# A change to a kernel

A Trainium2 kernel in Tile. Each change is traced through the code before it is run; then its result is given, and at the end why.

## The kernel

This version passes the check below.

~~~python
from contextlib import ExitStack
import concourse.bass as bass
import concourse.tile as tile
from concourse.ap import dram_disjoint_views
from concourse import mybir
from concourse.masks import make_identity
from concourse._compat import with_exitstack
F32 = mybir.dt.float32
U32 = mybir.dt.uint32
BF16 = mybir.dt.bfloat16
AF = mybir.ActivationFunctionType
ALU = mybir.AluOpType
AX = mybir.AxisListType
PSUM = bass.MemoryType.PSUM
DRAM = bass.MemoryType.DRAM
P = 128
TOPK = 4
PER = P - 2
BIG = float(2**23)
@with_exitstack
def kernel_body(
    ctx: ExitStack,
    tc: tile.TileContext,
    x: bass.AP,
    adjT: bass.AP,
    l0_w1: bass.AP,
    l0_b1: bass.AP,
    l0_w2: bass.AP,
    l0_b2: bass.AP,
    l1_w: bass.AP,
    l1_a: bass.AP,
    l2_ws: bass.AP,
    l2_wn: bass.AP,
    l3_k: bass.AP,
    l3_b: bass.AP,
    out: bass.AP,
):
    nc = tc.nc
    N, D = x.shape
    assert D == P
    T = -(-N // P)
    TAIL = N - (T - 1) * P
    KBS = [(k0, min(512, N - k0)) for k0 in range(0, N, 512)]
    NKB = len(KBS)
    GROUPS = [(t, min(t + 4, T)) for t in range(0, T, 4)]
    L0_RES = 5
    TAIL_RES = 6
    def width(t):
        return TAIL if t == T - 1 else P
    def cols(t):
        return slice(t * P, t * P + width(t))
    consts = ctx.enter_context(tc.tile_pool(name="consts", bufs=1))
    keep = ctx.enter_context(tc.tile_pool(name="keep", bufs=1))
    small = ctx.enter_context(tc.tile_pool(name="small", bufs=2))
    lay = ctx.enter_context(tc.tile_pool(name="lay", bufs=1))
    big = ctx.enter_context(tc.tile_pool(name="big", bufs=4))
    dram = ctx.enter_context(tc.tile_pool(name="dram", bufs=1, space=DRAM))
    ps_s = ctx.enter_context(tc.tile_pool(name="ps_s", bufs=2, space=PSUM))
    ps_a = ctx.enter_context(tc.tile_pool(name="ps_a", bufs=1, space=PSUM))
    ident = consts.tile([P, P], F32, name="ident")
    make_identity(nc, ident)
    ones = consts.tile([P, P], F32, name="ones")
    nc.vector.memset(ones, 1.0)
    ln_eps = consts.tile([P, 1], F32, name="ln_eps")
    nc.vector.memset(ln_eps, 1e-5)
    d2_eps = consts.tile([P, 1], F32, name="d2_eps")
    nc.vector.memset(d2_eps, 1e-10)
    xs = keep.tile([P, T, D], F32, name="xs")
    nc.vector.memset(xs[:, T - 1, :], 0.0)
    nc.scalar.dma_start(xs[:, : T - 1, :], x[: (T - 1) * P, :].rearrange("(t p) f -> p t f", p=P))
    nc.scalar.dma_start(xs[:TAIL, T - 1, :], x[(T - 1) * P :, :])
    def load_w(name, w):
        t = consts.tile([P, P], F32, name=name)
        nc.scalar.dma_start(t, w)
        return t
    def load_b(name, b):
        t = consts.tile([P, P], F32, name=name)
        nc.scalar.dma_start(t, bass.AP(tensor=b.tensor, offset=b.offset, ap=[[0, P], [1, P]]))
        return t
    w1, w2 = load_w("w1", l0_w1), load_w("w2", l0_w2)
    wg = load_w("wg", l1_w)
    ws, wn = load_w("ws", l2_ws), load_w("wn", l2_wn)
    w3 = load_w("w3", l3_k)
    b1, b2, b3 = load_b("b1", l0_b1), load_b("b2", l0_b2), load_b("b3", l3_b)
    a_nat = consts.tile([P, 2], F32, name="a_nat")
    with nc.allow_non_contiguous_dma(reason="256 elements"):
        nc.scalar.dma_start(
            a_nat, bass.AP(tensor=l1_a.tensor, offset=l1_a.offset, ap=[[1, P], [P, 2]])
        )
    ident_b = consts.tile([P, P], BF16, name="ident_b")
    nc.vector.tensor_copy(ident_b, ident)
    ones_b = consts.tile([P, P], BF16, name="ones_b")
    nc.vector.memset(ones_b, 1.0)
    node_id = consts.tile([P, T], F32, name="node_id")
    nc.gpsimd.iota(node_id, [[P, T]], base=0, channel_multiplier=1, allow_small_or_imprecise_dtypes=True)
    behind = consts.tile([P, T], F32, name="behind")
    nc.gpsimd.iota(behind[:, : T - 1], [[-P, T - 1]], base=N - P, channel_multiplier=0, allow_small_or_imprecise_dtypes=True)
    nc.vector.memset(behind[:, T - 1 :], 0.0)
    starts = consts.tile([P, T - 1], F32, name="starts")
    nc.gpsimd.iota(starts, [[PER, T - 1]], base=PER, channel_multiplier=0, allow_small_or_imprecise_dtypes=True)
    forty = consts.tile([P, 1], F32, name="forty")
    nc.vector.memset(forty, 40.0)
    zero = consts.tile([P, 2 * T], F32, name="zero")
    nc.vector.memset(zero, 0.0)
    tri = consts.tile([P, P], BF16, name="tri")
    nc.gpsimd.affine_select(
        out=tri, in_=ones_b, pattern=[[-1, P]], compare_op=ALU.is_ge, fill=0.0, base=0, channel_multiplier=1
    )
    pick = ident[:, 0:2]
    one_b = ones_b[:, 0:1]
    order_d = dram.tile([P * T, 2], F32, name="order_d")
    nowhere = consts.tile([P, T, 2], F32, name="nowhere")
    nc.vector.memset(nowhere[:, :, 0:1], 1e6)
    nc.vector.memset(nowhere[:, :, 1:2], -1e5)
    nc.scalar.dma_start(order_d.rearrange("(p t) c -> p t c", t=T), nowhere)
    LAST = -(-(N - (T - 1) * PER + 3) // 16) * 16
    HALF = KBS[NKB // 2][0]
    table = dram.tile([P * (T - 1) + LAST, N + 1], F32, name="table")
    turn = [0]
    def evacuate(dst, src):
        turn[0] ^= 1
        if turn[0]:
            nc.vector.tensor_copy(dst, src)
        else:
            nc.scalar.copy(dst, src)
    def pin(ins):
        return tc.keep_in_program_order(ins)
    def acc(b):
        return ps_a.tile([P, 512], F32, name=f"acc{b}")
    def span(g):
        return slice(GROUPS[g][0] * P, min(GROUPS[g][1] * P, N))
    def layernorm_relu(dst, g):
        t0, t1 = GROUPS[g]
        n = t1 - t0
        st = small.tile([P, 4, 6], F32, name="ln_st")
        mv = small.tile([P, 4, 2], F32, name="ln_mv")
        rs = small.tile([P, 4], F32, name="ln_rs")
        for t in range(t0, t1):
            nc.vector.bn_stats(st[:, t - t0, :], xs[:, t, :])
            nc.vector.bn_aggr(mv[:, t - t0, :], st[:, t - t0, :])
        root = nc.scalar.activation(rs[:, :n], mv[:, :n, 1], AF.Sqrt, bias=ln_eps)
        nc.vector.reciprocal(rs[:, :n], rs[:, :n])
        nm = small.tile([P, 4], F32, name="ln_nm")
        nc.vector.scalar_tensor_tensor(
            nm[:, :n], mv[:, :n, 0], -1.0, rs[:, :n], op0=ALU.mult, op1=ALU.mult
        )
        for t in range(t0, t1):
            o = t - t0
            nc.scalar.activation(
                dst[:, t, :],
                xs[:, t, :],
                AF.Relu,
                scale=rs[:, o : o + 1],
                bias=nm[:, o : o + 1],
            )
        return root
    def scale_nodes(dst, src, v, t0, t1):
        nc.vector.tensor_tensor(
            dst[:, t0:t1, :],
            src[:, t0:t1, :],
            v[:, t0:t1, None].to_broadcast([P, t1 - t0, D]),
            ALU.mult,
        )
    def inv_sqrt(name, v):
        r = small.tile([P, T], F32, name=name + "_s")
        nc.scalar.activation(r, v, AF.Sqrt)
        d = keep.tile([P, T], F32, name=name)
        nc.vector.reciprocal(d, r)
        return d
    def transposed(dst, src, g, copy=evacuate):
        t0, t1 = GROUPS[g]
        p = ps_s.tile([P, 512], F32, name="ps")
        for t in range(t0, t1):
            o = (t - t0) * P
            nc.tensor.transpose(
                p[:, o : o + width(t)], src[: width(t), t, :], ident[: width(t), : width(t)]
            )
        copy(dst[:, span(g)], p[:, : span(g).stop - span(g).start])
    def node_product(srcT, w, g, use, behind=False):
        t0, t1 = GROUPS[g]
        p = ps_s.tile([P, 4, P], F32, name="ps")
        for t in range(t0, t1):
            if w is None:
                nc.tensor.transpose(p[: width(t), t - t0, :], srcT[:, cols(t)], ident)
            else:
                mm = nc.tensor.matmul(
                    p[: width(t), t - t0, :], srcT[:, cols(t)], w, start=True, stop=True
                )
                if behind and t == t0:
                    pin(mm)
        for t in range(t0, t1):
            use(t, p[: width(t), t - t0, :])
    resident = {}
    pools = {}
    def chunk(i):
        if i in resident:
            return resident[i]
        if i >= T - pools["n"]:
            c = resident[i] = pools["res"].tile([P, N + 1], F32, name=f"res{i}")
        else:
            c = big.tile([P, N + 1], F32, name="chunk", tag="big")
        pin(nc.sync.dma_start(c[: width(i), :N], adjT[i * P : i * P + width(i), :]))
        return c
    def aggregate(y, done, more=None, kept=0):
        out = [acc(b) for b in range(NKB)]
        last = T - pools["n"]
        def product(i, b):
            k0, n = KBS[b]
            w = width(i)
            nc.tensor.matmul(
                out[b][:, :n],
                y[:w, i, :],
                chunk(i)[:w, k0 : k0 + n],
                start=(i == 0),
                stop=(i == T - 1),
            )
        for i in range(last):
            if more is not None:
                more(i)
            resident[i] = chunk(i)
            for b in range(NKB):
                product(i, b)
            if i < last - kept:
                del resident[i]
            if i % 2 and last + i // 2 < T:
                chunk(last + i // 2)
        if more is not None:
            for i in range(last, T):
                more(i)
        for b in range(NKB):
            for i in range(last, T):
                product(i, b)
            if b:
                done(b - 1, out)
        done(NKB - 1, out)
    NG = len(GROUPS)
    degs = keep.tile([P, T], F32, name="degs")
    nc.vector.memset(degs, 1.0)
    rows_open = ExitStack()
    res_rows = rows_open.enter_context(tc.tile_pool(name="rows", bufs=1))
    pools.update(res=res_rows, n=L0_RES)
    l0 = ExitStack()
    res = l0.enter_context(tc.tile_pool(name="l0_res", bufs=1))
    sums = [ps_s.tile([P, 512], F32, name="ps") for _ in range(2)]
    h0 = lay.tile([P, T, D], F32, name="h0", tag="Z")
    h0T = lay.tile([P, N], F32, name="h0T", tag="T")
    y1 = lay.tile([P, T, D], F32, name="y1", tag="Y")
    hw2 = lay.tile([P, T, D], F32, name="hw2", tag="H")
    nc.vector.memset(y1[:, T - 1, :], 0.0)
    nc.vector.memset(hw2[:, T - 1, :], 0.0)
    def weighted(g, part):
        t0, t1 = GROUPS[g]
        if part == 0:
            p = acc(g % 2)
            for t in range(t0, t1):
                o = (t - t0) * P
                mm = nc.tensor.transpose(
                    p[:, o : o + width(t)], h0[: width(t), t, :], ident[: width(t), : width(t)]
                )
                if t == t0:
                    pin(mm)
            nc.scalar.copy(h0T[:, span(g)], p[:, : span(g).stop - span(g).start])
            return
        dst, w = ((y1, w1), (hw2, w2))[part - 1]
        p = acc(2 * part + g % 2)
        for t in range(t0, t1):
            o = (t - t0) * P
            mm = nc.tensor.matmul(
                p[: width(t), o : o + P], h0T[:, cols(t)], w, start=True, stop=True
            )
            if t == t0:
                pin(mm)
        for a, e, n in ((t0, min(t1, T - 1), P), (max(t0, T - 1), t1, TAIL)):
            if a < e:
                (nc.scalar.copy, nc.vector.tensor_copy)[part - 1](
                    dst[:n, a:e, :],
                    p[:n, (a - t0) * P : (e - t0) * P].rearrange("p (t f) -> p t f", f=P),
                )
    for g in range(NG):
        layernorm_relu(h0, g)
    for i in range(T):
        c = chunk(i)
        w = width(i)
        if 3 <= i < 3 + 3 * NG:
            weighted((i - 3) // 3, i % 3)
        for b, (k0, n) in enumerate(KBS):
            g = 32 * (b % 4)
            nc.tensor.matmul(
                sums[b // 4][g : g + 32, :n],
                ones[:w, :32],
                c[:w, k0 : k0 + n],
                start=(i == 0),
                stop=(i == T - 1),
            )
    sum_rows = lay.tile([P, 1024], F32, name="sum_rows", tag="U")
    for half, p0, p1 in ((0, 0, 128), (1, 0, 32 * (NKB - 5)), (1, 32 * (NKB - 5), 32 * (NKB - 4))):
        n = KBS[4 * half + p0 // 32][1]
        evacuate(sum_rows[p0:p1, 512 * half : 512 * half + n], sums[half][p0:p1, :n])
    pd = [acc(j) for j in range(4)]
    for b, (t0, t1) in enumerate(GROUPS):
        j = b % 4
        for t in range(t0, t1):
            o = 512 * (b // 4) + P * (t % 4)
            nc.tensor.matmul(
                pd[j][: width(t), t : t + 1],
                sum_rows[32 * j : 32 * j + 1, o : o + width(t)],
                ones[32 * j : 32 * j + 1, :1],
                start=True,
                stop=True,
            )
    for b, (t0, t1) in enumerate(GROUPS):
        e = min(t1, T - 1)
        evacuate(degs[:, t0:e], pd[b % 4][:, t0:e])
    evacuate(degs[:TAIL, T - 1 :], pd[(NG - 1) % 4][:TAIL, T - 1 : T])
    dinv = inv_sqrt("dinv", degs)
    nc.gpsimd.tensor_tensor(xs, xs, b2[:, None, :].to_broadcast([P, T, D]), ALU.add)
    for t0, t1 in GROUPS:
        scale_nodes(y1, y1, dinv, t0, t1)
    uT = lay.tile([P, N], F32, name="u1T", tag="U")
    z = lay.tile([P, T, D], F32, name="z", tag="Z")
    zT = lay.tile([P, N], F32, name="zT", tag="T")
    sq = keep.tile([P, T, 1], F32, name="sq")
    parts = res.tile([P, T, 3], BF16, name="parts")
    rest = res.tile([P, T, 2], F32, name="rest")
    sq_rows = res.tile([3, N], BF16, name="sq_rows")
    nc.vector.memset(z[:, T - 1, :], 0.0)
    def make_z(t, p):
        w = width(t)
        nc.vector.scalar_tensor_tensor(
            z[:w, t, :], p, dinv[:w, t : t + 1], b1[:w, :], op0=ALU.mult, op1=ALU.add
        )
    def to_z(g, s1):
        t0, t1 = GROUPS[g]
        k0, n = KBS[g]
        evacuate(uT[:, k0 : k0 + n], s1[g][:, :n])
        node_product(uT, None, g, make_z)
        zv = z[:, t0:t1, :]
        nc.vector.scalar_tensor_tensor(zv, zv, 0.1, zv, op0=ALU.mult, op1=ALU.max)
        for t in range(t0, t1):
            junk = small.tile([P, D], F32, name="junk")
            nc.scalar.activation(junk, z[:, t, :], AF.Square, accum_out=sq[:, t, :])
        transposed(zT, z, g)
        r0, r1, r2 = sq[:, t0:t1, :], rest[:, t0:t1, 0:1], rest[:, t0:t1, 1:2]
        b0, b1_, b2_ = (parts[:, t0:t1, c : c + 1] for c in range(3))
        nc.vector.tensor_scalar(b0, r0, -0.5, None, op0=ALU.mult)
        nc.vector.scalar_tensor_tensor(r1, r0, -0.5, b0, op0=ALU.mult, op1=ALU.subtract)
        nc.vector.tensor_copy(b1_, r1)
        nc.vector.tensor_tensor(r2, r1, b1_, ALU.subtract)
        nc.vector.tensor_copy(b2_, r2)
        p = ps_s.tile([P, 512], F32, name="ps")
        for t in range(t0, t1):
            o = (t - t0) * P
            w = width(t)
            nc.tensor.matmul(
                p[:3, o : o + w], parts[:w, t, :], ident_b[:w, :w], start=True, stop=True
            )
        evacuate(sq_rows[:, span(g)], p[:3, : span(g).stop - span(g).start])
    aggregate(y1, to_z)
    wgT = consts.tile([P, P], F32, name="wgT")
    wga = consts.tile([P, 2], F32, name="wga")
    rep = consts.tile([P, P], F32, name="rep")
    wrow = consts.tile([P, P], F32, name="wrow")
    p = ps_s.tile([P, 512], F32, name="ps")
    pin(nc.tensor.transpose(p[:, :P], wg, ident))
    nc.vector.tensor_copy(wgT, p[:, :P])
    p = ps_s.tile([P, 512], F32, name="ps")
    nc.tensor.matmul(p[:, :2], wgT, a_nat, start=True, stop=True)
    nc.vector.tensor_copy(wga, p[:, :2])
    nc.vector.tensor_scalar(rep, ones, wga[:, 1:2], None, op0=ALU.mult)
    nc.tensor.matmul(
        p[:, P : 2 * P], wga[:, 1:2].to_broadcast([P, P]), ident, start=True, stop=True
    )
    nc.vector.tensor_copy(wrow, p[:, P : 2 * P])
    top_v = res.tile([P, T, 8], F32, name="top_v")
    top_i = res.tile([P, T, 8], U32, name="top_i")
    strips = []
    nc.vector.memset(top_v[:, T - 1, :], 0.0)
    for t in range(T):
        w = width(t)
        s = big.tile([P, N + 1], F32, name="strip", tag="big")[:, :N]
        zz = [acc(b) for b in range(NKB)]
        for b, (k0, n) in enumerate(KBS):
            mm = nc.tensor.matmul(
                zz[b][:w, :n], zT[:, cols(t)], zT[:, k0 : k0 + n], start=True, stop=False
            )
            if t == 1 and b == 0:
                pin(mm)
        for b, (k0, n) in enumerate(KBS):
            nc.tensor.matmul(
                zz[b][:w, :n], ones_b[:3, :w], sq_rows[:, k0 : k0 + n], start=False, stop=True
            )
            nc.scalar.copy(s[:w, k0 : k0 + n], zz[b][:w, :n])
        strips.append(s)
        nc.vector.max(top_v[:w, t, :], s[:w, :])
        if t < T - 2:
            nc.vector.max_index(top_i[:w, t, :], top_v[:w, t, :], s[:w, :])
    near_u = res.tile([P, T, TOPK], U32, name="near_u")
    near_t = small.tile([P, T, TOPK], U32, name="near_t")
    def row_numbers(w, t0, t1):
        i, q, u = (v[:w, t0:t1, :TOPK] for v in (top_i, near_t, near_u))
        nc.vector.tensor_scalar(q, i, 7, None, op0=ALU.logical_shift_right)
        nc.vector.tensor_scalar(u, i, 127, None, op0=ALU.bitwise_and)
        nc.vector.scalar_tensor_tensor(u, u, float(T), q, op0=ALU.mult, op1=ALU.add)
    def find_last(t):
        w = width(t)
        pin(nc.vector.max_index(top_i[:w, t, :], top_v[:w, t, :], strips[t][:w, :]))
    sim = res.tile([P, T, TOPK], F32, name="sim")
    pin(
        nc.vector.scalar_tensor_tensor(
            sim, top_v[:, :, :TOPK], -2.0, sq.to_broadcast([P, T, TOPK]), op0=ALU.mult, op1=ALU.add
        )
    )
    pin(nc.vector.tensor_scalar(sim, sim, 0.0, None, op0=ALU.max))
    nc.scalar.activation(sim, sim, AF.Sqrt, bias=d2_eps)
    nc.scalar.activation(sim, sim, AF.Exp, scale=-0.5)
    find_last(T - 2)
    row_numbers(P, 0, T - 1)
    deg2 = small.tile([P, T, 1], F32, name="deg2")
    pin(nc.vector.tensor_reduce(deg2, sim, AX.X, ALU.add))
    deg2s = small.tile([P, T], F32, name="deg2s")
    pin(nc.vector.tensor_tensor(deg2s, deg2[:, :, 0], degs, ALU.add))
    dinv2 = inv_sqrt("dinv2", deg2s)
    y2 = lay.tile([P, T, D], F32, name="y2", tag="Y")
    ydr = dram.tile([P * T, D], F32, name="ydr")
    for i in range(2):
        resident[i] = chunk(i)
    for t0, t1 in ((0, T // 2), (T // 2, T)):
        for t in range(t0, t1):
            if t % 2:
                nc.scalar.mul(y2[:, t, :], hw2[:, t, :], dinv2[:, t : t + 1])
            else:
                nc.vector.tensor_scalar(
                    y2[:, t, :], hw2[:, t, :], dinv2[:, t : t + 1], None, op0=ALU.mult
                )
        pin(
            nc.sync.dma_start(
                ydr.rearrange("(p t) f -> p t f", t=T)[:, t0:t1, :], y2[:, t0:t1, :]
            )
        )
    find_last(T - 1)
    row_numbers(TAIL, T - 1, T)
    simd = res.tile([P, T, TOPK], F32, name="simd")
    nc.vector.tensor_tensor(
        simd, sim, dinv2[:, :, None].to_broadcast([P, T, TOPK]), ALU.mult
    )
    def add_near(t, late=False):
        w = width(t)
        for k in range(TOPK):
            g = res.tile([P, D], F32, name="gath", bufs=24)
            nc.gpsimd.indirect_dma_start(
                out=g[:w, :],
                out_offset=None,
                in_=ydr[:, :],
                in_offset=bass.IndirectOffsetOnAxis(ap=near_u[:w, t, k : k + 1], axis=0),
            )
            term = nc.vector.scalar_tensor_tensor(
                xs[:w, t, :],
                g[:w, :],
                simd[:w, t, k : k + 1],
                xs[:w, t, :],
                op0=ALU.mult,
                op1=ALU.add,
            )
            if late and k == 0:
                pin(term)
    def vec(name, n=T, dt=F32):
        return keep.tile([P, n], dt, name=name)
    u2T = lay.tile([P, N], F32, name="u2T", tag="U")
    h1 = lay.tile([P, T, D], F32, name="h1", tag="H")
    hT = lay.tile([P, N], F32, name="h1T", tag="T")
    row_all = lay.tile([P, N], F32, name="row_all", tag="Z")
    r_nat, c_nat = vec("r_nat"), vec("c_nat")
    nc.vector.memset(r_nat[:, T - 1 :], -1e30)
    nc.vector.memset(c_nat[:, T - 1 :], -1e30)
    def add_l0(t, p):
        w = width(t)
        nc.vector.scalar_tensor_tensor(
            xs[:w, t, :], p, dinv2[:w, t : t + 1], xs[:w, t, :], op0=ALU.mult, op1=ALU.add
        )
    def to_x1(g, s2):
        k0, n = KBS[g]
        nc.scalar.copy(u2T[:, k0 : k0 + n], s2[g][:, :n])
        node_product(u2T, None, g, add_l0)
    own = keep.tile([P, T, P], BF16, name="own")
    r_ps = []
    def terms(g):
        t0, t1 = GROUPS[g]
        k0, n = KBS[g]
        if not r_ps:
            r_ps.append(acc(0))
        transposed(hT, h1, g, nc.scalar.copy)
        p = ps_s.tile([P, 512], F32, name="ps")
        nc.tensor.matmul(p[:, :n], rep, hT[:, k0 : k0 + n], start=True, stop=True)
        nc.scalar.copy(row_all[:, k0 : k0 + n], p[:, :n])
        for t in range(t0, t1):
            nc.tensor.transpose(
                r_ps[0][: width(t), t : t + 1], row_all[:1, cols(t)], ident[:1, :1]
            )
        nc.vector.tensor_copy(r_nat[:, t0:t1], r_ps[0][:, t0:t1])
    def last_terms(g):
        t0, t1 = GROUPS[g]
        k0, n = KBS[g]
        prod = res.tile([P, 4, D], F32, name="prod")
        nc.vector.tensor_tensor(
            prod[:, : t1 - t0, :],
            h1[:, t0:t1, :],
            wrow[:, None, :].to_broadcast([P, t1 - t0, D]),
            ALU.mult,
        )
        e = min(t1, T - 1)
        nc.vector.tensor_reduce(r_nat[:, t0:e], prod[:, : e - t0, :], AX.X, ALU.add)
        if e < t1:
            nc.vector.tensor_reduce(
                r_nat[:TAIL, e:t1], prod[:TAIL, e - t0 : t1 - t0, :], AX.X, ALU.add
            )
        p = ps_s.tile([P, 512], F32, name="ps")
        for t in range(t0, t1):
            w = width(t)
            o = (t - t0) * P
            nc.tensor.transpose(
                p[:, o : o + w], r_nat[:w, t : t + 1].to_broadcast([w, P]), ident[:w, :w]
            )
        return nc.scalar.copy(row_all[:, k0 : k0 + n], p[:, :n])
    c_ps = []
    def column_terms(g):
        if not c_ps:
            c_ps.append(acc(1))
        for t in range(*GROUPS[g]):
            pin(
                nc.tensor.matmul(
                    c_ps[0][: width(t), t : t + 1], hT[:, cols(t)], wga[:, 0:1], start=True, stop=True
                )
            )
    def own_tiles(g, pool):
        t0, t1 = GROUPS[g]
        for c0, c1, w in ((t0, min(t1, T - 1), P), (max(t0, T - 1), t1, TAIL)):
            n = c1 - c0
            if n <= 0:
                continue
            rows_ = row_all[:w, c0 * P : c0 * P + n * w].rearrange("p (t f) -> p t f", f=w)
            mine = r_nat[:w, c0:c1, None].to_broadcast([w, n, w])
            eq = pool.tile([P, 4, P], BF16, name="eq", tag="spare")[:w, :n, :w]
            pin(nc.vector.tensor_tensor(eq, rows_, mine, ALU.is_equal))
            nc.vector.tensor_tensor(
                eq, eq, tri[:w, None, :w].to_broadcast([w, n, w]), ALU.mult
            )
            o = own[:w, c0:c1, :w]
            nc.vector.tensor_tensor(o, rows_, mine, ALU.is_le)
            nc.vector.tensor_tensor(o, o, eq, ALU.subtract)
    late = {0: (15,), 1: (16,), 2: (17,), 3: (18, 19), 4: ()}
    def done_l0(g, s2):
        to_x1(g, s2)
        if g < NG - 1:
            layernorm_relu(h1, g)
            for t in late[g]:
                add_near(t, late=True)
        if 1 <= g < NG - 1:
            terms(g - 1)
        if g == NG - 1:
            last_terms(g - 1)
        if g > 2:
            column_terms(g - 3)
        if g in (2, 3):
            own_tiles(g - 2, res)
    for t in range(15):
        add_near(t)
    aggregate(y2, done_l0, kept=4)
    transposed(hT, h1, NG - 2, nc.scalar.copy)
    column_terms(NG - 3)
    for t in range(GROUPS[-1][0], T):
        add_near(t, late=True)
    layernorm_relu(h1, NG - 1)
    last_row = last_terms(NG - 1)
    transposed(hT, h1, NG - 1, nc.scalar.copy)
    column_terms(NG - 2)
    with tc.issue_after(last_row.ins):
        tables = nc.scalar.preload_act_table_set("natural_log_exp_and_others")
    l0.close()
    l1 = ExitStack()
    flags = l1.enter_context(tc.tile_pool(name="l1_flags", bufs=3))
    spare = l1.enter_context(tc.tile_pool(name="l1_spare", bufs=1))
    row_turn = [0]
    def rowtile(name):
        i = row_turn[0]
        row_turn[0] = (i + 1) % L0_RES
        return res_rows.tile([P, N + 1], F32, name=name, tag=f"res{T - L0_RES + i}")
    cnt, cn = (acc(2), acc(3)), (acc(4), acc(5))
    def node_max(name, v, p):
        hi = small.tile([P, 1], F32, name="hi_n")
        nc.vector.tensor_reduce(hi, v, AX.X, ALU.max)
        nc.tensor.matmul(p, hi.to_broadcast([P, P]), ident, start=True, stop=True)
        top = vec(name, 1)
        nc.vector.tensor_reduce(top, p, AX.X, ALU.max)
        return top
    rmax = node_max("rmax", r_nat, r_ps[0][:, 256:384])
    r_n = vec("r_n")
    nc.vector.tensor_scalar(r_n, r_nat, rmax, None, op0=ALU.subtract)
    w_n = vec("w_n")
    with tc.issue_after(tables.ins):
        nc.scalar.activation(w_n, r_n, AF.Exp, scale=0.01)
    pay = keep.tile([P, T, 2], F32, name="pay")
    nc.vector.tensor_copy(pay[:, :, 0], node_id)
    nc.vector.tensor_copy(pay[:, :, 1], r_n)
    later = vec("later")
    nc.vector.memset(later[:, T - 1 :], 0.0)
    to_u = vec("to_u", dt=U32)
    seen = lay.tile([P, N], BF16, name="seen", tag="H")
    apart = dram_disjoint_views(order_d[:, :], T)
    tot = [ps_s.tile([P, 512], F32, name="ps") for _ in range(2)]
    QUARTER = N // 4
    SPLIT = QUARTER // 2
    assert N % 4 == 0
    def place(t):
        w = width(t)
        rt = r_nat[:w, t : t + 1]
        a, e = t * P, t * P + w
        def count(mask, c0, c1, first):
            b = c0 // 512
            g = 32 * (b % 4)
            nc.tensor.matmul(
                cnt[b // 4][g : g + 32, c0 - 512 * b : c1 - 512 * b],
                ones_b[:w, :32],
                mask,
                start=(t == 0 and first),
                stop=(c1 == e and c1 in (512 * b + 512, N)),
            )
        count(own[:w, t, :w], a, e, True)
        if e < N:
            mk = flags.tile([P, N], BF16, name="mask")
            if t in (2, 6):
                nc.vector.tensor_scalar(
                    mk[:w, e:],
                    row_all[:w, e:],
                    rt,
                    0.0,
                    op0=ALU.is_le,
                    op1=ALU.add,
                    accum_out=later[:w, t : t + 1],
                )
            else:
                nc.vector.tensor_scalar(mk[:w, e:], row_all[:w, e:], rt, None, op0=ALU.is_le)
                nc.scalar.activation(
                    seen[:w, e:], mk[:w, e:], AF.Copy, accum_out=later[:w, t : t + 1]
                )
            for b, (k0, n) in enumerate(KBS):
                c0, c1 = max(e, k0), k0 + n
                if c0 < c1:
                    count(mk[:w, c0:c1], c0, c1, k0 > a)
    def places_of(b):
        t0, t1 = GROUPS[b]
        n = KBS[b][1]
        g = 32 * (b % 4)
        mine = spare.tile([P, 512], F32, name="mine", bufs=2)
        nc.vector.tensor_copy(mine[g : g + 1, :n], cnt[b // 4][g : g + 1, :n])
        for t in range(t0, t1):
            w = width(t)
            o = (t - t0) * P
            nc.tensor.matmul(
                cn[b % 2][:w, t : t + 1],
                mine[g : g + 1, o : o + w],
                ones[g : g + 1, :1],
                start=True,
                stop=True,
            )
        nc.vector.tensor_tensor(
            later[:, t0:t1], behind[:, t0:t1], later[:, t0:t1], ALU.subtract
        )
        for c0, c1, w in ((t0, min(t1, T - 1), P), (max(t0, T - 1), t1, TAIL)):
            if c0 < c1:
                nc.vector.tensor_tensor(
                    to_u[:w, c0:c1], cn[b % 2][:w, c0:c1], later[:w, c0:c1], ALU.add
                )
        for t in range(t0, t1):
            w = width(t)
            nc.gpsimd.indirect_dma_start(
                out=apart[t],
                out_offset=bass.IndirectOffsetOnAxis(ap=to_u[:w, t : t + 1], axis=0),
                in_=pay[:w, t, :],
                in_offset=None,
            )
    here = sorted(resident)
    todo = here + [t for t in range(T) if t not in resident]
    assert len(here) == 4 + L0_RES
    def total_chunk(t, n):
        if t in resident:
            return resident.pop(t)
        if n < 2:
            c = lay.tile([P, N], F32, name="chunk" + "YU"[n], tag="YU"[n])
        elif n < 6:
            c = big.tile([P, N + 1], F32, name="chunk", tag="big")
        else:
            c = rowtile("chunk")
        w = width(t)
        pin(nc.sync.dma_start(c[:w, :N], adjT[t * P : t * P + w, :]))
        return c
    def total(x_):
        t = todo[x_]
        w = width(t)
        c = early.pop(t, None) or total_chunk(t, x_ - len(here))
        for half in range(2):
            for g in range(4):
                k0 = QUARTER * g + SPLIT * half
                n = (SPLIT, QUARTER - SPLIT)[half]
                nc.tensor.matmul(
                    tot[half][32 * g : 32 * g + 32, :n],
                    w_n[:w, t : t + 1].to_broadcast([w, 32]),
                    c[:w, k0 : k0 + n],
                    start=(x_ == 0),
                    stop=(x_ == T - 1),
                )
    early = {todo[len(here) + n]: total_chunk(todo[len(here) + n], n) for n in range(2)}
    def node_terms():
        column_terms(NG - 1)
        nc.vector.tensor_copy(c_nat[:, : T - 1], c_ps[0][:, : T - 1])
        nc.vector.tensor_copy(c_nat[:TAIL, T - 1 :], c_ps[0][:TAIL, T - 1 : T])
        cmax = node_max("cmax", c_nat, c_ps[0][:, 384:512])
        nc.vector.tensor_scalar(cmx, cmax, rmax, -1.0, op0=ALU.add, op1=ALU.mult)
        c_n = vec("c_n")
        nc.vector.tensor_scalar(c_n, c_nat, rmax, None, op0=ALU.add)
        nc.vector.tensor_scalar(hb, c_n, 0.0, -0.495, op0=ALU.max, op1=ALU.mult)
        nc.scalar.activation(s_n, c_n, AF.Exp, scale=0.99)
        nc.scalar.activation(sig, hb, AF.Exp)
    cmx = vec("cmx", 1)
    s_n, sig, hb = vec("s_n"), vec("sig"), vec("hb")
    done = 0
    for t in range(T):
        place(t)
        if t % 4 == 3 or t == T - 1:
            places_of(t // 4)
        if t in (2, 5, 8, 11):
            own_tiles(2 + t // 3, spare)
        if t == 14:
            node_terms()
        if 1 <= t <= len(here) + 2 or t % 2 == 0 and t:
            total(done)
            done += 1
    moving = []
    def row_place():
        m = big.tile([P, N + 1], F32, name="mov", tag="big")
        moving.append(m)
        return m
    first = row_place()
    pin(nc.vector.memset(first[0:1, :N], 0.0))
    nc.vector.memset(first[:, N : N + 1], 0.0)
    nc.vector.memset(first[0:1, N : N + 1], 1.0)
    for x_ in range(done, T):
        total(x_)
    assert not resident
    sg = lay.tile([P, N], BF16, name="sg", tag="H")
    signs = vec("signs")
    nc.vector.memset(signs[:, T - 1 :], 0.0)
    def signs_of(t):
        w = width(t)
        pin(
            nc.scalar.activation(
                sg[:w, :],
                row_all[:w, :],
                AF.Sign,
                bias=c_nat[:w, t : t + 1],
                accum_out=signs[:w, t : t + 1],
            )
        )
    for t in range(4):
        signs_of(t)
    def places(q, n):
        ge = spare.tile([P, T, n, T - 1], F32, name="ge", tag="spare")
        nc.vector.tensor_tensor(
            ge,
            q[:, :, :, None].to_broadcast([P, T, n, T - 1]),
            starts[:, None, None, :].to_broadcast([P, T, n, T - 1]),
            ALU.is_ge,
        )
        qt = small.tile([P, T, n], F32, name="qt")
        nc.vector.tensor_reduce(qt, ge, AX.X, ALU.add)
        return qt
    srtT = keep.tile([T, P, 2], F32, name="srtT")
    nc.vector.memset(srtT[:, :2, 0:1], 1e6)
    nc.vector.memset(srtT[:, :2, 1:2], -1e5)
    nc.gpsimd.dma_start(srtT[:, 2:, :], order_d[: T * PER, :].rearrange("(t f) c -> t f c", f=PER))
    p = acc(0)
    pin(nc.tensor.transpose(p[:PER, :T], srtT[:, 2:, 0], ident[:T, :T]))
    pin(nc.tensor.transpose(p[:, T : 2 * T], srtT[:, :, 1], ident[:T, :T]))
    src_u, rs = vec("src_u", dt=U32), vec("rs")
    nc.vector.tensor_copy(src_u[:PER, :], p[:PER, :T])
    nc.vector.tensor_copy(rs, p[:, T : 2 * T])
    def fetch(t):
        m = moving[t] if t < len(moving) else row_place()
        if t:
            pin(nc.vector.memset(m[:, N : N + 1], 0.0))
        nc.gpsimd.indirect_dma_start(
            out=m[2:, :N],
            out_offset=None,
            in_=adjT[:, :],
            in_offset=bass.IndirectOffsetOnAxis(ap=src_u[:PER, t : t + 1], axis=0),
            bounds_check=N - 1,
            oob_is_err=False,
        )
    tots = spare.tile([P, QUARTER], F32, name="tots", tag="spare")
    for half in range(2):
        x0 = tots[:, SPLIT * half : (SPLIT, QUARTER)[half]]
        nc.scalar.copy(x0, tot[half][:, : x0.shape[1]])
        nc.vector.scalar_tensor_tensor(x0, x0, 0.0, x0, op0=ALU.is_equal, op1=ALU.add)
    for g in range(4):
        (nc.scalar, nc.sync)[g % 2].dma_start(
            first[1:2, QUARTER * g : QUARTER * (g + 1)], tots[32 * g : 32 * g + 1, :]
        )
    for t in range(3):
        fetch(t)
    wk = vec("wk")
    nc.vector.scalar_tensor_tensor(wk, degs, 0.0, w_n, op0=ALU.not_equal, op1=ALU.mult)
    pw, nw, kn = vec("pw"), vec("nw"), vec("kn")
    nc.scalar.activation(pw, rs, AF.Exp)
    nc.scalar.activation(nw, rs, AF.Exp, scale=0.01)
    nc.vector.tensor_scalar(kn, rs, cmx, None, op0=ALU.max)
    nc.scalar.activation(kn, kn, AF.Exp, scale=-0.99)
    nc.vector.tensor_scalar(pw, pw, pick[:, 0:1], None, op0=ALU.add)
    nc.vector.tensor_scalar(nw, nw, -1.0, pick[:, 1:2], op0=ALU.mult, op1=ALU.add)
    wt = lay.tile([P, T, P], F32, name="wt", tag="U")
    nc.vector.tensor_copy(wt[:, :, 0], pw)
    nc.vector.tensor_copy(wt[:, :, 1], nw)
    for t0, t1 in GROUPS:
        p = acc(1 + t0 // 4 % 5)
        for t in range(t0, t1):
            o = (t - t0) * P
            mm = nc.tensor.matmul(
                p[:, o : o + P],
                kn[:, t : t + 1].to_broadcast([P, P]),
                ident,
                start=True,
                stop=True,
            )
            if t == t0:
                pin(mm)
        for t in range(t0, t1):
            o = (t - t0) * P
            nc.scalar.activation(
                wt[:, t, 2:],
                p[:, o + 2 : o + P],
                AF.Relu,
                scale=pw[:, t : t + 1],
                bias=nw[:, t : t + 1],
            )
    xw = lay.tile([P, T, D], F32, name="xw", tag="Y")
    def keep_xw(t, p):
        nc.vector.tensor_copy(xw[: width(t), t, :], p)
    q = keep.tile([P, T, 2], F32, name="q")
    hi_u, lo_u = vec("hi_u", dt=U32), vec("lo_u", dt=U32)
    def row_places():
        nc.vector.tensor_scalar(q[:, :, 0], signs, 0.5, N / 2 - 0.25, op0=ALU.mult, op1=ALU.add)
        nc.vector.tensor_scalar(q[:, :, 0], q[:, :, 0], BIG, None, op0=ALU.add)
        nc.vector.tensor_scalar(q[:, :, 0], q[:, :, 0], -BIG, None, op0=ALU.add)
        nc.vector.tensor_scalar(q[:, :, 1], q[:, :, 0], -1.0, None, op0=ALU.add)
        qt = places(q, 2)
        nc.vector.scalar_tensor_tensor(q, qt, 2.0, q, op0=ALU.mult, op1=ALU.add)
        nc.vector.tensor_scalar(hi_u, q[:, :, 0], 2.0, None, op0=ALU.add)
        nc.vector.tensor_scalar(lo_u, q[:, :, 1], 2.0, None, op0=ALU.add)
    EKBS = KBS[:-1] + [(KBS[-1][0], KBS[-1][1] + 1)]
    nc.sync.dma_start(table[:2, :], moving[0][:2, :])
    for t in range(T):
        if t + 3 < T:
            fetch(t + 3)
        o = rowtile("knots")
        for b, (k0, n) in enumerate(EKBS):
            p = acc(b)
            nc.tensor.matmul(
                p[:, :n], wt[:, t, :], moving[t][:, k0 : k0 + n], start=True, stop=True
            )
            if t < T - 1:
                nc.vector.tensor_copy(moving[t + 1][:2, k0 : k0 + n], p[:2, :n])
            (nc.vector.tensor_copy if b in (2, 5) else nc.scalar.copy)(o[:, k0 : k0 + n], p[:, :n])
        if t + 4 < T:
            signs_of(t + 4)
        if t == T - 3:
            row_places()
        if t % 3 == 2 and t // 3 < NG:
            node_product(hT, wg, t // 3, keep_xw, behind=True)
        s0 = 0 if t else 2
        if t < T - 1:
            nc.sync.dma_start(table[t * P + s0 : (t + 1) * P, :], o[s0:, :])
    for c in (slice(0, HALF), slice(HALF, N + 1)):
        nc.sync.dma_start(table[(T - 1) * P : (T - 1) * P + LAST, c], o[:LAST, c])
    pin(nc.vector.tensor_scalar(row_all, row_all, rmax, 0.99, op0=ALU.subtract, op1=ALU.mult))
    pin(nc.scalar.activation(row_all, row_all, AF.Exp, bias=forty))
    inv_s, hb40 = vec("inv_s"), vec("hb40")
    nc.scalar.activation(inv_s, hb, AF.Exp, scale=2.0, bias=forty)
    nc.vector.tensor_scalar(hb40, hb, -1.0, -40.0, op0=ALU.mult, op1=ALU.add)
    l1.close()
    rows_open.close()
    pools.clear()
    l1 = ExitStack()
    fin = l1.enter_context(tc.tile_pool(name="l1_fin", bufs=1))
    py = [acc(b) for b in range(NKB)]
    rows, factors = {}, {}
    def fetch_rows(t):
        w = width(t)
        lo = big.tile([P, N + 1], F32, name="lo", tag="big")
        hi = fin.tile([P, N + 1], F32, name="hi", bufs=6)
        for dst, idx in ((lo, lo_u), (hi, hi_u)):
            nc.gpsimd.indirect_dma_start(
                out=dst[:w, :],
                out_offset=None,
                in_=table[:, :],
                in_offset=bass.IndirectOffsetOnAxis(ap=idx[:w, t : t + 1], axis=0),
            )
        rows[t] = lo, hi
    def interpolation(ts):
        n = len(ts)
        v = small.tile([P, 2, 5], F32, name="lam", bufs=3)
        if width(ts[-1]) < P:
            nc.vector.memset(v, 1.0)
        d, up, lam, kap = (v[:, :n, c : c + 1] for c in range(4))
        for x_, t in enumerate(ts):
            w = width(t)
            lo, hi = rows[t]
            e_lo, e_hi = lo[:w, N : N + 1], hi[:w, N : N + 1]
            pin(
                nc.vector.tensor_scalar(
                    v[:w, x_, 0:1], e_hi, e_lo, 1e-37, op0=ALU.subtract, op1=ALU.max
                )
            )
            nc.vector.tensor_tensor(v[:w, x_, 1:2], s_n[:w, t : t + 1], e_lo, ALU.subtract)
            factors[t] = v[:w, x_, 3:4], v[:w, x_, 4:5]
        nc.vector.reciprocal(d, d)
        nc.vector.tensor_tensor(lam, up, d, ALU.mult)
        nc.vector.tensor_scalar(lam, lam, 1e-25, 1.0, op0=ALU.max, op1=ALU.min)
        nc.vector.reciprocal(kap, lam)
        pin(nc.vector.tensor_scalar(kap, kap, -1.0, None, op0=ALU.add))
        for x_, t in enumerate(ts):
            nc.scalar.mul(v[:, x_, 4:5], v[:, x_, 2:3], sig[:, t : t + 1])
    def parts_of(t):
        return [slice(0, HALF), slice(HALF, N)] if t < 1 or t >= T - 2 else [slice(0, N)]
    def divided(t):
        w = width(t)
        lo, hi = rows[t]
        kap, sc = factors[t]
        for c in parts_of(t):
            num = hi[:w, c]
            pin(
                nc.vector.scalar_tensor_tensor(
                    num, lo[:w, c], kap, num, op0=ALU.mult, op1=ALU.add
                )
            )
            nc.scalar.activation(num, num, AF.Ln, scale=sc)
            nc.scalar.activation(num, num, AF.Exp, scale=-1.0, bias=hb40[:w, t : t + 1])
    def weighed(t):
        w = width(t)
        att = rows[t][1]
        for c in parts_of(t):
            pin(
                nc.vector.scalar_tensor_tensor(
                    att[:w, c],
                    row_all[:w, c],
                    inv_s[:w, t : t + 1],
                    att[:w, c],
                    op0=ALU.max,
                    op1=ALU.mult,
                )
            )
        for b, (k0, n) in enumerate(KBS):
            nc.tensor.matmul(
                py[b][:, :n],
                xw[:w, t, :],
                att[:w, k0 : k0 + n],
                start=(t == 0),
                stop=(t == T - 1),
            )
    sets = [(t,) for t in range(4)] + [(t, t + 1) for t in range(4, T, 2)]
    for ts in sets:
        for t in ts:
            fetch_rows(t)
        interpolation(ts)
        for t in ts:
            divided(t)
            if t:
                weighed(t - 1)
    weighed(T - 1)
    l1.close()
    tl = ctx.enter_context(ExitStack())
    pools.update(res=tl.enter_context(tc.tile_pool(name="t_res", bufs=1)), n=TAIL_RES)
    yT = lay.tile([P, N], F32, name="yT", tag="U")
    attended = lay.tile([P, T, D], F32, name="attended", tag="Y")
    for b, (k0, n) in enumerate(KBS):
        evacuate(yT[:, k0 : k0 + n], py[b][:, :n])
    def attend(t, p):
        w = width(t)
        nc.vector.tensor_scalar(attended[:w, t, :], p, wk[:w, t : t + 1], None, op0=ALU.mult)
    def ahead(step, lead):
        def more(i):
            if i == 0:
                for g in range(min(lead + 1, NG)):
                    step(g)
            elif i % 4 == 0 and i // 4 + lead < NG:
                step(i // 4 + lead)
        return more
    rdeg = keep.tile([P, T], F32, name="rdeg")
    nc.vector.tensor_scalar(rdeg, degs, 1.0, None, op0=ALU.max)
    nc.vector.reciprocal(rdeg, rdeg)
    u3T = lay.tile([P, N], F32, name="u3T", tag="U")
    h2 = lay.tile([P, T, D], F32, name="h2", tag="H")
    h2T = lay.tile([P, N], F32, name="h2T", tag="T")
    def add_x(t, p):
        w = width(t)
        nc.vector.tensor_tensor(xs[:w, t, :], p, xs[:w, t, :], ALU.add)
    def to_h2(g, s3):
        k0, n = KBS[g]
        evacuate(u3T[:, k0 : k0 + n], s3[g][:, :n])
        node_product(u3T, None, g, add_x)
        layernorm_relu(h2, g)
    aggregate(attended, to_h2, ahead(lambda g: node_product(yT, None, g, attend), 1))
    def own(i):
        if i % 2 == 0 and 4 <= i < 4 + 2 * NG:
            g = (i - 4) // 2
            transposed(h2T, h2, g)
            node_product(h2T, ws, g, add_x)
    u4T = lay.tile([P, N], F32, name="u4T", tag="U")
    h3 = lay.tile([P, T, D], F32, name="h3", tag="Y")
    def add_l2(t, p):
        w = width(t)
        nc.vector.scalar_tensor_tensor(
            xs[:w, t, :], p, rdeg[:w, t : t + 1], xs[:w, t, :], op0=ALU.mult, op1=ALU.add
        )
    def to_h3(g, s4):
        k0, n = KBS[g]
        evacuate(u4T[:, k0 : k0 + n], s4[g][:, :n])
        node_product(u4T, wn, g, add_l2)
        layernorm_relu(h3, g)
    aggregate(h2, to_h3, own)
    u5T = lay.tile([P, N], F32, name="u5T", tag="Z")
    def add_l3(t, p):
        w = width(t)
        r = small.tile([P, D], F32, name="l3")
        nc.vector.tensor_tensor(r[:w, :], p, b3[:w, :], ALU.add)
        nc.vector.scalar_tensor_tensor(
            xs[:w, t, :], r[:w, :], 0.0, xs[:w, t, :], op0=ALU.max, op1=ALU.add
        )
        if t == T - 1:
            nc.sync.dma_start(out[t * P :, :], xs[:w, t, :])
        if t % 4 == 3 or t == T - 2:
            t0 = t - t % 4
            nc.sync.dma_start(
                out[t0 * P : (t + 1) * P, :].rearrange("(t p) f -> p t f", p=P),
                xs[:, t0 : t + 1, :],
            )
    def to_out(g, s5):
        k0, n = KBS[g]
        evacuate(u5T[:, k0 : k0 + n], s5[g][:, :n])
        node_product(u5T, w3, g, add_l3)
    aggregate(h3, to_out)
_INS = [
    "x",
    "adj",
    "L0_gnn_W1",
    "L0_gnn_b1",
    "L0_gnn_W2",
    "L0_gnn_b2",
    "L1_gnn_W",
    "L1_gnn_a",
    "L2_gnn_W_self",
    "L2_gnn_W_neigh",
    "L3_gnn_kernel",
    "L3_gnn_bias",
]
def kernel(**inputs):
    import numpy as _np
    import concourse.bacc as _bacc
    import concourse.tile as _tile
    from concourse import mybir as _mybir
    from concourse.bass_utils import run_bass_kernel_spmd as _run
    nc = _bacc.Bacc("TRN2", target_bir_lowering=False, num_devices=1)
    arrays, args = {}, []
    for name in _INS:
        a = _np.asarray(inputs[name])
        a = _np.ascontiguousarray(a.T if name == "adj" else a)
        arrays[f"in_{name}_dram"] = a
        args.append(
            nc.dram_tensor(
                f"in_{name}_dram", a.shape, _mybir.dt.from_np(a.dtype), kind="ExternalInput"
            ).ap()
        )
    o = nc.dram_tensor(
        "out_0_dram", tuple(inputs["x"].shape), _mybir.dt.float32, kind="ExternalOutput"
    ).ap()
    with _tile.TileContext(nc) as tc:
        kernel_body(tc, *args, o)
    r = _run(nc, [arrays], core_ids=[0])
    return r.results[0]["out_0_dram"]
~~~

## The check

Each version is built for the chip and then run in the instruction-level simulator with its race detector on. The run must end, and the outputs must be finite and agree with the reference within bounds. A version can fail by a data race, a semaphore race, a deadlock, NaN or inf, wrong values, a read of memory that it has not written, or a refusal by the build. The simulator fills memory that was never written with NaN and refuses most reads of bytes that still belong to an earlier tile. Tile gives a tile its slot at its first write; tiles of one tag take their slots in the order in which the code first writes them, while other ready work may be reordered; a deadlock over slots is found when the kernel is built. The race detector takes semaphore waits and drains, with what follows from them, as order. Queue order serves between TensorE's matmuls and transposes, except in the row-tile case below; on another engine it does not order a compute instruction's write after an earlier compute instruction's read, whatever the distance. It also counts as data races, when nothing orders them, two engines on one PSUM bank and 32-partition quadrant, reads included; two matmuls from different row tiles of one tiling mode into one bank and quadrant; and two Pool instructions in which different Q7 cores both read or both write the same 16 partitions, the cores being counted from each operand's start partition. A wait on an engine's compute instruction covers its earlier compute instructions. Most reads of SBUF or PSUM bytes last written under another tensor's name are refused, padding included.

## Change 1, to the kernel above

~~~diff
--- before.py
+++ after.py
@@ -57,6 +57,25 @@
     dram = ctx.enter_context(tc.tile_pool(name="dram", bufs=1, space=DRAM))
     ps_s = ctx.enter_context(tc.tile_pool(name="ps_s", bufs=2, space=PSUM))
     ps_a = ctx.enter_context(tc.tile_pool(name="ps_a", bufs=1, space=PSUM))
+    def pin(ins):
+        return tc.keep_in_program_order(ins)
+    resident = {}
+    pools = {}
+    def chunk(i):
+        if i in resident:
+            return resident[i]
+        if i >= T - pools["n"]:
+            c = resident[i] = pools["res"].tile([P, N + 1], F32, name=f"res{i}")
+        else:
+            c = big.tile([P, N + 1], F32, name="chunk", tag="big")
+        pin(nc.sync.dma_start(c[: width(i), :N], adjT[i * P : i * P + width(i), :]))
+        return c
+    rows_open = ExitStack()
+    res_rows = rows_open.enter_context(tc.tile_pool(name="rows", bufs=1))
+    pools.update(res=res_rows, n=L0_RES)
+    FIRST = 4
+    for i in range(FIRST):
+        resident[i] = chunk(i)
     ident = consts.tile([P, P], F32, name="ident")
     make_identity(nc, ident)
     ones = consts.tile([P, P], F32, name="ones")
@@ -71,11 +90,11 @@
     nc.scalar.dma_start(xs[:TAIL, T - 1, :], x[(T - 1) * P :, :])
     def load_w(name, w):
         t = consts.tile([P, P], F32, name=name)
-        nc.scalar.dma_start(t, w)
+        nc.gpsimd.dma_start(t, w)
         return t
     def load_b(name, b):
         t = consts.tile([P, P], F32, name=name)
-        nc.scalar.dma_start(t, bass.AP(tensor=b.tensor, offset=b.offset, ap=[[0, P], [1, P]]))
+        nc.gpsimd.dma_start(t, bass.AP(tensor=b.tensor, offset=b.offset, ap=[[0, P], [1, P]]))
         return t
     w1, w2 = load_w("w1", l0_w1), load_w("w2", l0_w2)
     wg = load_w("wg", l1_w)
@@ -84,7 +103,7 @@
     b1, b2, b3 = load_b("b1", l0_b1), load_b("b2", l0_b2), load_b("b3", l3_b)
     a_nat = consts.tile([P, 2], F32, name="a_nat")
     with nc.allow_non_contiguous_dma(reason="256 elements"):
-        nc.scalar.dma_start(
+        nc.gpsimd.dma_start(
             a_nat, bass.AP(tensor=l1_a.tensor, offset=l1_a.offset, ap=[[1, P], [P, 2]])
         )
     ident_b = consts.tile([P, P], BF16, name="ident_b")
@@ -112,7 +131,7 @@
     nowhere = consts.tile([P, T, 2], F32, name="nowhere")
     nc.vector.memset(nowhere[:, :, 0:1], 1e6)
     nc.vector.memset(nowhere[:, :, 1:2], -1e5)
-    nc.scalar.dma_start(order_d.rearrange("(p t) c -> p t c", t=T), nowhere)
+    nc.gpsimd.dma_start(order_d.rearrange("(p t) c -> p t c", t=T), nowhere)
     LAST = -(-(N - (T - 1) * PER + 3) // 16) * 16
     HALF = KBS[NKB // 2][0]
     table = dram.tile([P * (T - 1) + LAST, N + 1], F32, name="table")
@@ -123,8 +142,6 @@
             nc.vector.tensor_copy(dst, src)
         else:
             nc.scalar.copy(dst, src)
-    def pin(ins):
-        return tc.keep_in_program_order(ins)
     def acc(b):
         return ps_a.tile([P, 512], F32, name=f"acc{b}")
     def span(g):
@@ -190,17 +207,6 @@
                     pin(mm)
         for t in range(t0, t1):
             use(t, p[: width(t), t - t0, :])
-    resident = {}
-    pools = {}
-    def chunk(i):
-        if i in resident:
-            return resident[i]
-        if i >= T - pools["n"]:
-            c = resident[i] = pools["res"].tile([P, N + 1], F32, name=f"res{i}")
-        else:
-            c = big.tile([P, N + 1], F32, name="chunk", tag="big")
-        pin(nc.sync.dma_start(c[: width(i), :N], adjT[i * P : i * P + width(i), :]))
-        return c
     def aggregate(y, done, more=None, kept=0):
         out = [acc(b) for b in range(NKB)]
         last = T - pools["n"]
@@ -236,9 +242,6 @@
     NG = len(GROUPS)
     degs = keep.tile([P, T], F32, name="degs")
     nc.vector.memset(degs, 1.0)
-    rows_open = ExitStack()
-    res_rows = rows_open.enter_context(tc.tile_pool(name="rows", bufs=1))
-    pools.update(res=res_rows, n=L0_RES)
     l0 = ExitStack()
     res = l0.enter_context(tc.tile_pool(name="l0_res", bufs=1))
     sums = [ps_s.tile([P, 512], F32, name="ps") for _ in range(2)]
@@ -292,26 +295,37 @@
                 start=(i == 0),
                 stop=(i == T - 1),
             )
+        if i < FIRST:
+            del resident[i]
     sum_rows = lay.tile([P, 1024], F32, name="sum_rows", tag="U")
     for half, p0, p1 in ((0, 0, 128), (1, 0, 32 * (NKB - 5)), (1, 32 * (NKB - 5), 32 * (NKB - 4))):
         n = KBS[4 * half + p0 // 32][1]
         evacuate(sum_rows[p0:p1, 512 * half : 512 * half + n], sums[half][p0:p1, :n])
-    pd = [acc(j) for j in range(4)]
-    for b, (t0, t1) in enumerate(GROUPS):
-        j = b % 4
-        for t in range(t0, t1):
-            o = 512 * (b // 4) + P * (t % 4)
-            nc.tensor.matmul(
-                pd[j][: width(t), t : t + 1],
-                sum_rows[32 * j : 32 * j + 1, o : o + width(t)],
-                ones[32 * j : 32 * j + 1, :1],
-                start=True,
-                stop=True,
-            )
-    for b, (t0, t1) in enumerate(GROUPS):
-        e = min(t1, T - 1)
-        evacuate(degs[:, t0:e], pd[b % 4][:, t0:e])
-    evacuate(degs[:TAIL, T - 1 :], pd[(NG - 1) % 4][:TAIL, T - 1 : T])
+    pd = [acc(half) for half in range(2)]
+    for half, groups in ((0, 4), (1, NG - 4)):
+        for c in range(4):
+            o = 512 * half + P * c
+            g0 = 0
+            while g0 < groups:
+                g1, w = g0, min(P, max(0, N - 512 * (4 * half + g0) - P * c))
+                while g1 < groups and min(P, max(0, N - 512 * (4 * half + g1) - P * c)) == w:
+                    g1 += 1
+                if w:
+                    r0, r1 = 32 * g0, 32 * g1
+                    nc.tensor.transpose(
+                        pd[half][:w, P * c + r0 : P * c + r1],
+                        sum_rows[r0:r1, o : o + w],
+                        ident[r0:r1, r0:r1],
+                    )
+                g0 = g1
+    for half, groups in ((0, 4), (1, (T - 1) // 4 - 4)):
+        nc.vector.tensor_copy(
+            degs[:, 16 * half : 16 * half + 4 * groups].rearrange("p (g c) -> p g c", c=4),
+            pd[half].rearrange("p (c g r) -> p g c r", c=4, g=4)[:, :groups, :, 0],
+        )
+    for t in range((T - 1) // 4 * 4, T):
+        j = P * (t % 4) + 32 * (t // 4 - 4)
+        nc.vector.tensor_copy(degs[: width(t), t : t + 1], pd[1][: width(t), j : j + 1])
     dinv = inv_sqrt("dinv", degs)
     nc.gpsimd.tensor_tensor(xs, xs, b2[:, None, :].to_broadcast([P, T, D]), ALU.add)
     for t0, t1 in GROUPS:
~~~

### Trace

1. The diff, hunk by hunk.
- Hunk 1: `pin`, `resident`, `pools`, `chunk` and the pool `rows` move to the top. Chunks 0..3 are loaded at once into the four slots of tag `big`.
- Hunks 2-4: `load_w`, `load_b`, `a_nat` and the `order_d` fill move from the ScalarE queue to the GpSimd queue.
- Hunks 5-7: the old definitions are removed.
- Hunk 8: `del resident[i]` for `i < FIRST`. `pd` shrinks from `acc0..acc3` to `acc0, acc1`. Transposes of `sum_rows` blocks replace the one-column matmuls, and three groups of VectorE copies fill `degs`.

2. Sizes. N is not printed. The passing evacuation uses rows `32*(NKB-5)` to `32*(NKB-4)` of half 1, and `acc(b)` for `b < NKB` with the two `ps_s` banks allows NKB ≤ 6. With NKB = 5 the middle entry would be an empty range, so NKB = 6. `late` covers tiles 15..19 and the last group starts at 20. `sets` pairs `(t, t+1)` from 4, so T is even: 22 or 24. `own_tiles(2 + t//3)` reaches group 5, so NG = 6. The `sets` loop and `assert N % 4 == 0` fit N = 2708, T = 22, TAIL = 20, `KBS[5] = (2560, 148)`; that value serves as the worked case. In general N lies between 2689 and 3072.

3. Early chunks. `chunk(0..3)` has `i < T - 5`, so each takes a `big` slot, and bufs=4 holds four. In the degree loop `chunk(i)` returns the resident tile for i = 0..3, the matmuls read it, and `del resident[i]` drops it. `chunk(4)` waits for chunk 0's release, which depends on six matmuls that need only `ones` and chunk 0. No cycle forms. After the loop `resident` holds only T-5..T-1, as before, so `aggregate` reloads chunk 0 and `assert len(here) == 4 + L0_RES` keeps its count. The pool `rows` still opens after the `ctx` pools and before `l0_res`, so pool nesting and space are unchanged.

4. DMAs on GpSimd. All are plain fp32 copies with no cast and no transpose. `load_b` repeats its source with step 0, and a repeated source is allowed. `a_nat` is 256 one-element descriptors. The `order_d` fill is followed by the scatters into `apart[t]` on the same queue; queue order would not order them, but Tile draws waits from tile accesses whatever the engine, and that edge is not altered here. Could descriptor generation count as two Pool instructions on different Q7 cores? The Trainium skill does not say how a DMA trigger is counted; this stays a small open risk.

5. What `sum_rows` holds. Rows 0..127 at columns 0..511 (half 0). Rows 0..31 at columns 512..1023 (b = 4). Rows 32..63 at columns 512..659 (b = 5, n = 148).

6. Transposes, half 0. Widths are `N - 512*g0 - 128*c` ≥ 128 for g0 ≤ 3, so one block r0 = 0, r1 = 128 per c. Each writes `acc0[:128, 128c : 128c+128]` from written bytes. All four use the full array and one bank, so TensorE queue order covers them.

7. Transposes, half 1, groups = 2, into `pd[1] = acc1`, with N = 2708.
- c = 0: g0 = 0 gives w = 128; g = 1 gives min(128, 148) = 128. One block, rows 0:64, output `acc1[:128, 0:64]`.
- c = 1: g0 = 0 gives 128; g = 1 gives 148 - 128 = 20. Two blocks. First: `sum_rows[0:32, 640:768]`, `ident[0:32, 0:32]`, output `acc1[:128, 128:160]`. Second: `sum_rows[32:64, 640:660]`, `ident[32:64, 32:64]`, output `acc1[:20, 160:192]`.
- c = 2 and 3: rows 0:32 only, since w = 0 for g = 1; outputs at columns 256:288 and 384:416.
All reads lie inside the ranges of step 5; 640:660 ends at the written edge.

8. Do two row tiles now write one bank and quadrant? At c = 1 the first transpose takes operands from partitions 0..31, row tile 0. The next takes both operands from partitions 32..63, row tile 32. The Trainium skill, "TensorE: Matmul & The Clock Gate", states that the row position comes from where the operands start in SBUF and that matmuls in distinct row groups run concurrently. Both write bank `acc1`; the first covers quadrants 0..3, the second quadrant 0. The Trainium skill, "PSUM — Partial Sum Buffer", states that different row tiles may not access one bank at once, disjoint columns or not, and that software must synchronise them. Between the two lines stands only `g0 = g1`; no other engine reads `acc1` until all transposes are traced, so no semaphore falls between them, and Tile gives TensorE pairs queue order only. The removed code kept them apart with `pd[j]`, `j = b % 4`: row tile `32*j` had its own bank. That separation is gone.

9. Are they of one tiling mode? Both have 32 rows. The c = 1 pair differs in output width, 128 against 20 partitions, so the column tile size may differ: 128 against 32. The transposes at c = 2 and 3 are again 32 × 128. If the detector keys the mode on rows and columns together, the row-32 transpose (32 × 32) has no partner of its own mode in `acc1`, and the rule as worded would not fire. If it keys on row size, or if the builder keeps 128 columns, it fires. For T = 24 the split falls at c = 3 with the same shape of pair. The Trainium skill does not say how the mode is chosen for a 20-column operand. No wait or drain stands between the two writes on the lines shown either way.

10. Values. `acc[p, 128c + 32g + r]` is the column sum for node `512*(4*half+g) + 128c + p`, tile `16*half + 4g + c`. The view `p (c g r) -> p g c r` at r = 0 matches `degs` viewed as `(g c)`. Half 1 has groups = 21//4 - 4 = 1: columns 0, 128, 256, 384, all written on 128 partitions. Tail loop: t = 20 gives j = 32, written at c = 0 on 128 partitions; t = 21 gives j = 160 on 20 partitions, written at c = 1. `degs[20:, 21]` keeps its memset 1.0. The `start` clearing of bits harms nothing, since no group accumulates.

11. Readers of `acc0` and `acc1` are now VectorE alone, each one PSUM input in fp32. Removing seven `evacuate` calls flips `turn`, which only swaps engines on later copies, and Tile serialises two engines on a bank.

12. Weighing. Loads, slots, indices and values close in steps 3, 6, 7 and 10. The one open fault is step 8: transposes from row tiles 0 and 32 into bank `acc1`, quadrant 0, with nothing but queue order between them. Whether the detector counts it turns on the tiling mode of step 9. The forecast is a PSUM bank race at the c = 1 pair of half 1, with a pass as the alternative if the modes are held to differ.

Verdict before the run: it fails with a data race (chance of passing: 36 in 100).

### Result

The version failed with a data race.

~~~text
PsumBankConflict: PSUM bank conflict (core 0): PE WRITE(acc1_545) and the earlier PE WRITE(acc1_545) both use PSUM bank 5, partitions 0-31, and nothing orders them: the earlier instruction is PE instruction #204 and engine PE is only synchronized with PE instructions through #202. PSUM collision: two Tensor Engine matmuls from different row tiles (stationary operands at SBUF partitions 0 and 32, tiling mode 32x128) write the same PSUM bank quadrant (partitions 0-127 and 0-19) without ordering. The PE array runs different row tiles of one tiling mode concurrently; on trn2 this is NRT error 1004 (PSUM_COLLISION) at 4 or more fp32 columns per matmul and silently wrong sums at 1-2 columns.
Prior Instruction I-551 :  PE Matmult out=[dt.float32@acc1_545_set+128:[[512, 128], [1, 32]]] in=[dt.float32@ident_89_set:[[128, 32], [1, 32]], dt.float32@sum_rows_540_set+640:[[1024, 32], [1, 128]]] start_tensor_calc=True stop_tensor_calc=True is_transpose=True tile_size=(32, 128) tile_position=(0, 0) 
Current Instruction I-552 :  PE Matmult out=[dt.float32@acc1_545_set+160:[[512, 20], [1, 32]]] in=[dt.float32@ident_89_set+4128:[[128, 32], [1, 32]], dt.float32@sum_rows_540_set+33408:[[1024, 32], [1, 20]]] start_tensor_calc=True stop_tensor_calc=True is_transpose=True tile_size=(32, 32) tile_position=(32, 0) 
~~~

## Trying a fix

Step 8 found this fault. I-551 is its first c = 1 transpose, `ident[0:32, 0:32]` at tile position (0, 0); I-552 is the second, at (32, 0). Both write `acc1_545`, bank 5, quadrant 0. The 32x128 and 32x32 sizes of step 9 did not exempt them. A split block needs its own bank.

~~~diff
--- before.py
+++ after.py
@@ -302,5 +302,5 @@
         n = KBS[4 * half + p0 // 32][1]
         evacuate(sum_rows[p0:p1, 512 * half : 512 * half + n], sums[half][p0:p1, :n])
-    pd = [acc(half) for half in range(2)]
+    pd = [acc(j) for j in range(3)]
     for half, groups in ((0, 4), (1, NG - 4)):
         for c in range(4):
@@ -314,5 +314,5 @@
                     r0, r1 = 32 * g0, 32 * g1
                     nc.tensor.transpose(
-                        pd[half][:w, P * c + r0 : P * c + r1],
+                        pd[half + (g0 > 0)][:w, P * c + r0 : P * c + r1],
                         sum_rows[r0:r1, o : o + w],
                         ident[r0:r1, r0:r1],
@@ -326,5 +326,6 @@
     for t in range((T - 1) // 4 * 4, T):
         j = P * (t % 4) + 32 * (t // 4 - 4)
-        nc.vector.tensor_copy(degs[: width(t), t : t + 1], pd[1][: width(t), j : j + 1])
+        src = pd[1 + (width(t) < P)]
+        nc.vector.tensor_copy(degs[: width(t), t : t + 1], src[: width(t), j : j + 1])
     dinv = inv_sqrt("dinv", degs)
     nc.gpsimd.tensor_tensor(xs, xs, b2[:, None, :].to_broadcast([P, T, D]), ALU.add)
~~~

Only the 20-column block starts at g0 = 1, so `acc2` receives row tile 32 alone and `acc1` keeps row tile 0. Tile 20 is full and stays in the merged block in `acc1`; tile 21 is read at column 160 of `acc2`. The original also used `acc2` here, so PSUM space and slot order hold. The remaining risk is a later fault hidden so far, from the Pool DMAs or the flipped `turn`. A pass is likely. Chance of passing: 85 in 100.

The patched version passed the check.

The run confirms that the pair is gone, and `turn` and the GpSimd DMAs, run only with the rest of the change, brought no fault; the patched version was not run on a chip. The patch cures the fault: the two row tiles write separate banks, with no wait added. It gives up one more bank, `acc2`, of the two that the change saved. The printed lines show no second place to mend.

## Why change 1 failed

The deciding rule is in the message and in the Trainium skill, "PSUM — Partial Sum Buffer": different row tiles may not use one bank at once, and software must order them. Before the change `pd[j]` with `j = b % 4` protected these lines, one bank per row tile.

A chip would likely be harmed. The skill measured error 1004 at four or more fp32 columns, and these writes have 32. Its measurement covers one tiling mode; this mixed-width pair was not run on a chip.

The trace in hindsight. Step 8 decided it, with the right pair and ranges.

N = 2708 was a worked case in the trace; the message settles it, since a 20-column block of half 1 at offset 640 on rows 32:64 gives N = 2560 + 128 + 20. Step 9's doubt is settled for the detector, which counts this 32x128 and 32x32 pair as one mode. Step 4's doubt is settled for the simulator, since the patched version keeps the GpSimd DMAs and passes.

To carry over. When matmuls or transposes with operands from different 32-partition starts are regrouped into fewer PSUM tiles, list the row tile and the bank of each one, including ragged tail blocks. Two row tiles of one tiling mode that would write one bank and quadrant need separate banks, separate quadrants, or a wait or an explicit drain between them, and a differing output width did not exempt the pair here.
